# A change to a kernel

A Trainium2 kernel in Tile for eight cores. Each change is traced through the code before it is run; then its result is given, and at the end why.

## The inputs

From the reference program:

~~~python
kernel_name = 'mk_perceiver_d1_seqx_r8_58e566'
~~~

The reference program's inputs, by name, type and shape, before any split over the cores:

~~~text
x: bfloat16 [32, 64, 256]
ctx_2048: bfloat16 [32, 1601, 256]
L0_xattn_wq: bfloat16 [256, 256]
L0_xattn_bq: bfloat16 [256]
L0_xattn_wkv: bfloat16 [512, 256]
L0_xattn_bkv: bfloat16 [512]
L0_xattn_wp: bfloat16 [256, 256]
L0_xattn_bp: bfloat16 [256]
L0_attn_x_proj_w: bfloat16 [160, 256]
L0_attn_dt_proj_w: bfloat16 [256, 128]
L0_attn_dt_proj_b: bfloat16 [256]
L0_attn_A_log: bfloat16 [256, 16]
L0_attn_D_param: bfloat16 [256]
L0_ffn_gate_w: bfloat16 [64, 256]
L0_ffn_w_gate: bfloat16 [64, 96, 256]
L0_ffn_w_up: bfloat16 [64, 96, 256]
L0_ffn_w_down: bfloat16 [64, 256, 96]
~~~

## The kernel

This version passes the check below.

~~~python
import numpy as np
import ml_dtypes
import concourse.bass as bass
import concourse.tile as tile
from concourse import mybir
BF = mybir.dt.bfloat16
F32 = mybir.dt.float32
AF = mybir.ActivationFunctionType
OP = mybir.AluOpType
AX = mybir.AxisListType
PSUM = bass.MemoryType.PSUM
MAGIC = 12582912.0
KEYS = 1601
KT = 13
def input_shard_spec():
    return {
        "x": (("core_a", "core_b", "hbm"), None, None),
        "ctx_2048": (("core_a", "core_b", "hbm"), None, None),
    }
def _consts():
    p = np.arange(128)
    ident = np.eye(128)
    mask4 = ((p[:, None] // 16) % 4 == np.arange(4)[None, :])
    red = (p[:, None] % 8 == np.arange(8)[None, :])
    tri = (p[:, None] < p[None, :])
    c = np.concatenate([ident, mask4, red, tri], axis=1).astype(np.float32)
    return c.astype(ml_dtypes.bfloat16)
def kernel(tc, ins, outs):
    nc = tc.nc
    P = {k.replace("L0_", ""): v for k, v in ins.items()}
    out = outs[0]
    from contextlib import ExitStack
    from itertools import chain, zip_longest
    def zip_gens(*gens):
        for _ in zip_longest(*gens):
            yield
    es = ExitStack()
    with es:
        ec = es.enter_context
        cp = ec(tc.tile_pool(name="const", bufs=1))
        wp_ = ec(tc.tile_pool(name="work", bufs=2))
        lp = ec(tc.tile_pool(name="late", bufs=2))
        att_es = ec(ExitStack())
        atp = att_es.enter_context(tc.tile_pool(name="att", bufs=1))
        sp = ec(tc.tile_pool(name="spsum", bufs=2, space=PSUM))
        mp = ec(tc.tile_pool(name="mpsum", bufs=2, space=PSUM))
        ap_ = ec(tc.tile_pool(name="apsum", bufs=2, space=PSUM))
        def misc(shape, dt=F32):
            return mp.tile(shape, dt, name="misc", tag="misc")
        nc.scalar.preload_act_table_set("natural_log_exp_and_others")
        eps = cp.tile([128, 1], F32, name="eps")
        nc.gpsimd.memset(eps[:], 1e-5)
        mhalf = cp.tile([128, 1], F32, name="mhalf")
        nc.gpsimd.memset(mhalf[:], -0.5)
        x_t = cp.tile([128, 2, 256], BF, name="x_t")
        for p in range(2):
            nc.sync.dma_start(x_t[:, p, :], P["x"][2 * p : 2 * p + 2].rearrange("b l d -> (b l) d"))
        wq_n = cp.tile([128, 2, 256], BF, name="wq_n")
        nc.sync.dma_start(wq_n[:], P["xattn_wq"].rearrange("(t p) d -> p t d", p=128))
        cst_d = nc.inline_tensor(_consts(), name="cst_tab")
        cst = cp.tile([128, 268], BF, name="cst")
        nc.sync.dma_start(cst[:], cst_d[:, :])
        ident = cst[:, 0:128]
        red = cst[:, 132:140]
        tri = cst[:, 140:268]
        mask4 = cp.tile([128, 4], F32, name="mask4")
        nc.vector.tensor_copy(mask4[:], cst[:, 128:132])
        lastk = cp.tile([4, 256], BF, name="lastk")
        nc.sync.dma_start(lastk[:], P["ctx_2048"][:, 1600, :])
        wkvT = cp.tile([128, 2, 512], BF, name="wkvT")
        nc.sync.dma_start_transpose(wkvT[:], P["xattn_wkv"][:, :])
        cT = []
        def load_ctx(b):
            cT.append(atp.tile([128, 2, 1616], BF, name=f"cT{b}", tag="cT", bufs=3))
            nc.sync.dma_start_transpose(cT[b][:, :, 0:1600], P["ctx_2048"][b, 0:1600, :])
        for b in range(3):
            load_ctx(b)
        wp_n = cp.tile([128, 2, 256], BF, name="wp_n")
        nc.gpsimd.dma_start(wp_n[:], P["xattn_wp"].rearrange("(t p) d -> p t d", p=128))
        col = cp.tile([128, 4, 2], BF, name="col")
        with nc.allow_non_contiguous_dma("small vectors"):
            nc.gpsimd.dma_start(col[:, 0, :], P["xattn_bq"].rearrange("(t p) -> p t", p=128))
            nc.gpsimd.dma_start(col[:, 1, :], P["attn_dt_proj_b"].rearrange("(t p) -> p t", p=128))
            nc.gpsimd.dma_start(col[:, 2, :], P["attn_D_param"].rearrange("(t p) -> p t", p=128))
        colf = cp.tile([128, 4, 2], F32, name="colf")
        nc.vector.tensor_copy(colf[:, 0:3, :], col[:, 0:3, :])
        bv_b = cp.tile([128, 256], BF, name="bv_b")
        nc.gpsimd.dma_start(bv_b[:], P["xattn_bkv"][256:512].partition_broadcast(128))
        bp_b = cp.tile([128, 256], BF, name="bp_b")
        nc.gpsimd.dma_start(bp_b[:], P["xattn_bp"][0:256].partition_broadcast(128))
        alog = cp.tile([128, 2, 16], BF, name="alog")
        nc.gpsimd.dma_start(alog[:], P["attn_A_log"].rearrange("(t p) n -> p t n", p=128))
        xpT = cp.tile([128, 2, 160], BF, name="xpT")
        nc.sync.dma_start_transpose(xpT[:], P["attn_x_proj_w"][:, :])
        dtpT = cp.tile([128, 1, 256], BF, name="dtpT")
        nc.sync.dma_start_transpose(dtpT[:], P["attn_dt_proj_w"][:, :])
        gwT = cp.tile([128, 2, 64], BF, name="gwT")
        nc.sync.dma_start_transpose(gwT[:], P["ffn_gate_w"][:, :])
        wgT = cp.tile([128, 2, 6144], BF, name="wgT")
        wuT = cp.tile([128, 2, 6144], BF, name="wuT")
        wdT = cp.tile([128, 2, 48, 128], BF, name="wdT")
        wg_f = P["ffn_w_gate"].rearrange("e f d -> (e f) d")
        wu_f = P["ffn_w_up"].rearrange("e f d -> (e f) d")
        def load_wd(t):
            wdN = cp.tile([128, 64, 96], BF, name="wdN", tag="wdN")
            nc.gpsimd.dma_start(wdN[:], P["ffn_w_down"][:, t * 128 : (t + 1) * 128, :].rearrange("e d f -> d e f"))
            return wdN
        wdN = load_wd(0)
        for s in range(4):
            if s == 2:
                nc.sync.dma_start_transpose(wdT[:, 0], wdN[:].rearrange("d e f -> d (e f)"))
                wdN = load_wd(1)
            nc.sync.dma_start_transpose(wgT[:, :, s * 1536 : (s + 1) * 1536], wg_f[s * 1536 : (s + 1) * 1536, :])
            nc.sync.dma_start_transpose(wuT[:, :, s * 1536 : (s + 1) * 1536], wu_f[s * 1536 : (s + 1) * 1536, :])
        nc.sync.dma_start_transpose(wdT[:, 1], wdN[:].rearrange("d e f -> d (e f)"))
        def ln_stats(src, name, r=slice(0, 128)):
            st = wp_.tile([128, 6], F32, name=f"st_{name}", tag="st")
            mv = wp_.tile([128, 2], F32, name=f"mv_{name}", tag="mv")
            nc.vector.bn_stats(st[r], src)
            nc.vector.bn_aggr(mv[r], st[r])
            return mv
        def ln_rstd(mv, r=slice(0, 128), on_act=True):
            if on_act:
                nc.scalar.activation(mv[r, 1:2], mv[r, 1:2], AF.Ln, bias=eps[r])
                nc.scalar.activation(mv[r, 1:2], mv[r, 1:2], AF.Exp, scale=-0.5)
            else:
                nc.gpsimd.tensor_tensor(mv[r, 1:2], mv[r, 1:2], eps[r], OP.add)
                nc.gpsimd.tensor_tensor(mv[r, 1:2], mv[r, 1:2], mhalf[r], OP.pow)
        def quant(src, name, dq, perm=False, r=slice(0, 128)):
            am = wp_.tile([128, 1], F32, name=f"am_{name}", tag="am")
            nc.vector.tensor_reduce(am[r], src, AX.X, OP.max, apply_absolute_value=True)
            s = wp_.tile([128, 1], F32, name=f"s_{name}", tag="qs")
            nc.vector.tensor_scalar(s[r], am[r], 1.0 / 127.0, 1e-8, OP.mult, OP.max)
            inv = wp_.tile([128, 1], F32, name=f"inv_{name}", tag="qinv")
            nc.vector.reciprocal(inv[r], s[r])
            y = wp_.tile([128, 256], F32, name=f"y_{name}", tag="qy")
            nc.vector.tensor_scalar(y[r], src, inv[r], MAGIC, OP.mult, OP.add)
            nc.vector.tensor_scalar(y[r], y[r], MAGIC + 127.0, MAGIC - 127.0, OP.min, OP.max)
            q = wp_.tile([128, 256], BF, name=f"q_{name}", tag="qq")
            if perm:
                nc.vector.tensor_scalar(
                    q[:].rearrange("p (h a d) -> p h a d", h=2, d=16), y[:].rearrange("p (a h d) -> p h a d", h=2, d=16),
                    MAGIC, s[:], OP.subtract, OP.mult,
                )
            elif dq:
                nc.vector.tensor_scalar(q[r], y[r], MAGIC, s[r], OP.subtract, OP.mult)
            else:
                nc.vector.tensor_scalar(q[r], y[r], MAGIC, None, OP.subtract)
            return q, s
        def transpose2(src, dst, r=slice(0, 128)):
            n = r.stop - r.start
            ps = misc([128, 2, n], BF)
            for t in range(2):
                nc.tensor.transpose(ps[:, t, :], src[r, t * 128 : (t + 1) * 128], ident[r, r])
            nc.vector.tensor_copy(dst, ps[:])
        xdT = cp.tile([128, 2, 256], BF, name="xdT")
        wqT = cp.tile([128, 2, 256], BF, name="wqT")
        wpT = cp.tile([128, 2, 256], BF, name="wpT")
        qbd = atp.tile([128, 2, 4, 4, 64], BF, name="qbd")
        def x_side(p):
            mv = ln_stats(x_t[:, p, :], f"x{p}")
            yield
            ln_rstd(mv)
            xn = wp_.tile([128, 256], F32, name="xn", tag="xn")
            nc.vector.tensor_scalar(xn[:], x_t[:, p, :], mv[:, 0:1], mv[:, 1:2], OP.subtract, OP.mult)
            yield
            q, _ = quant(xn[:], f"x{p}", True)
            yield
            transpose2(q, xdT[:, :, p * 128 : (p + 1) * 128])
            yield
        def w_side(src, dst, name, perm):
            for p in range(2):
                q, _ = quant(src[:, p, :], f"{name}{p}", True, perm=perm)
                yield
                transpose2(q, dst[:, :, p * 128 : (p + 1) * 128])
                yield
        bqm = cp.tile([128, 2, 4], F32, name="bqm")
        for t in range(2):
            nc.gpsimd.tensor_tensor(bqm[:, t, :], mask4[:], colf[:, 0, t : t + 1].to_broadcast([128, 4]), OP.mult)
        def q_side(p):
            for t in range(2):
                ps = misc([128, 128])
                for k in range(2):
                    nc.tensor.matmul(
                        ps[:], wqT[:, k, t * 128 : (t + 1) * 128], xdT[:, k, p * 128 : (p + 1) * 128], start=(k == 0), stop=(k == 1)
                    )
                for h in range(4):
                    o_ = qbd[:, t, 2 * p : 2 * p + 2, h, :]
                    i_ = ps[:].rearrange("p (b q) -> p b q", b=2)
                    if t == 1 and p == 0:
                        nc.scalar.activation(o_, i_, AF.Identity, scale=mask4[:, h : h + 1], bias=bqm[:, t, h : h + 1])
                    else:
                        nc.vector.tensor_scalar(o_, i_, colf[:, 0, t : t + 1], mask4[:, h : h + 1], OP.add, OP.mult)
                yield
        lastTs = cp.tile([128, 2, 4], BF, name="lastTs")
        def last_keys():
            lastT = misc([128, 2, 4], BF)
            for t in range(2):
                nc.tensor.transpose(lastT[:, t, :], lastk[:, t * 128 : (t + 1) * 128], ident[0:4, 0:4])
            nc.vector.tensor_copy(lastTs[:], lastT[:])
            for b in range(3):
                nc.vector.tensor_copy(cT[b][:, :, 1600:1601], lastTs[:, :, b : b + 1])
        def run(*gens):
            for g in gens:
                for _ in g:
                    pass
        asel = cp.tile([128, 2, 16, 16, 8], BF, name="asel")
        diagD = cp.tile([128, 2, 128], BF, name="diagD")
        rsel = cp.tile([128, 16, 16, 8], BF, name="rsel")
        xbc = cp.tile([128, 2, 2, 16, 8], BF, name="xbc")
        x1 = [cp.tile([128, 256], F32, name=f"x1_{p}") for p in range(2)]
        x2 = x1
        def scan_consts():
            for p in range(2):
                nc.gpsimd.tensor_tensor(x1[p][:], x_t[:, p, :], bp_b[:], OP.add)
            aneg = cp.tile([128, 2, 16], F32, name="aneg")
            nc.scalar.activation(aneg[:], alog[:], AF.Exp)
            anb = cp.tile([128, 2, 16], BF, name="anb")
            nc.gpsimd.tensor_scalar(anb[:], aneg[:], -1.0, None, OP.mult)
            for t in range(2):
                nc.gpsimd.tensor_tensor(
                    asel[:, t],
                    ident.rearrange("p (g j) -> p g j", j=8).unsqueeze(2).to_broadcast([128, 16, 16, 8]),
                    anb[:, t, :].unsqueeze(1).unsqueeze(3).to_broadcast([128, 16, 16, 8]),
                    OP.mult,
                )
            nc.gpsimd.tensor_copy(rsel[:], ident.rearrange("p (g j) -> p g j", j=8).unsqueeze(2).to_broadcast([128, 16, 16, 8]))
            for k in range(2):
                nc.gpsimd.tensor_copy(
                    xbc[:, k], xpT[:, k, 128:160].rearrange("p (i n) -> p i n", i=2).unsqueeze(3).to_broadcast([128, 2, 16, 8])
                )
            for t in range(2):
                nc.gpsimd.tensor_scalar(diagD[:, t, :], ident, colf[:, 2, t : t + 1], None, OP.mult)
        vt = [atp.tile([128, KT, 16, 17], BF, name=f"vt{i}") for i in range(2)]
        kts = [atp.tile([128, 2, KEYS], BF, name=f"kts{i}") for i in range(2)]
        for i in range(2):
            nc.gpsimd.memset(vt[i][:, :, :, 16:17], 1.0)
        def evac(dst, src, act):
            if act:
                nc.scalar.copy(dst, src)
            else:
                nc.vector.tensor_copy(dst, src)
        def kproj(b, c0, t, act=False):
            n = min(512, KEYS - c0)
            ps = misc([128, 512])
            for k in range(2):
                nc.tensor.matmul(
                    ps[:, :n], wkvT[:, k, t * 128 : (t + 1) * 128], cT[b][:, k, c0 : c0 + n], start=(k == 0), stop=(k == 1)
                )
            evac(kts[b % 2][:, t, c0 : c0 + n], ps[:, :n], act)
        def vproj(b, k0, act=False):
            v_ = vt[b % 2]
            ps = misc([128, 2, 256])
            nk = min(2, KT - k0)
            for i in range(nk):
                kn = min(128, KEYS - (k0 + i) * 128)
                for k in range(2):
                    nc.tensor.matmul(
                        ps[:kn, i, :], cT[b][:, k, (k0 + i) * 128 : (k0 + i) * 128 + kn], wkvT[:, k, 256:512], start=(k == 0), stop=(k == 1)
                    )
            if nk == 2:
                evac(v_[:, k0 : k0 + 2, :, 0:16], ps[:].rearrange("p i (h d) -> p i h d", d=16), act)
            else:
                nc.vector.tensor_copy(v_[:kn, k0, :, 0:16], ps[:kn, 0, :].rearrange("p (h d) -> p h d", d=16))
        def kv_units(b):
            u = []
            for c in range(4):
                u += [(kproj, b, c * 512, 0), (kproj, b, c * 512, 1), (vproj, b, 4 * c)]
                if c < 3:
                    u.append((vproj, b, 4 * c + 2))
            return u
        def scores(i):
            b, k = divmod(i, KT)
            kt_ = kts[b % 2]
            kn = min(128, KEYS - k * 128)
            s = sp.tile([128, 2, 2, 256], F32, name="s", tag="s")
            for t in range(2):
                for r in range(2):
                    nc.tensor.matmul(
                        s[:kn, r, t, :],
                        kt_[64 * r : 64 * r + 64, t, k * 128 : k * 128 + kn],
                        qbd[64 * r : 64 * r + 64, t, b].rearrange("p h q -> p (h q)"),
                        start=True, stop=True, tile_position=(64 * r, 0),
                    )
            return s
        def weights(i, s):
            kn = min(128, KEYS - (i % KT) * 128)
            e = atp.tile([128, 2, 2, 256], BF, name="e", tag="e", bufs=3)
            nc.scalar.activation(e[:kn], s[:kn], AF.Exp, scale=0.25)
            return e
        def values(i, e, o_ps):
            b, k = divmod(i, KT)
            kn = min(128, KEYS - k * 128)
            for hp in range(8):
                t, r, h2 = hp // 4, (hp % 4) // 2, hp % 2
                nc.tensor.matmul(
                    o_ps[:, hp, :],
                    e[:kn, r, t, h2 * 128 : h2 * 128 + 128],
                    vt[b % 2][:kn, k, 2 * hp : 2 * hp + 2, :].rearrange("p h d -> p (h d)"),
                    start=(k == 0 and hp == 0), stop=(k == KT - 1), skip_group_check=True,
                )
        o_tok = [cp.tile([128, 2, 8, 16], F32, name=f"o_tok{p}") for p in range(2)]
        def normalize(b, o_ps):
            j = b % 2
            rec = wp_.tile([128, 8], F32, name="rec", tag="rec")
            for h2 in range(2):
                r = slice(64 * h2, 64 * h2 + 64)
                nc.vector.reciprocal(rec[r], o_ps[r, :, 16 + 17 * h2])
                nc.vector.tensor_tensor(
                    o_tok[b // 2][64 * j : 64 * j + 64, h2], o_ps[r, :, 17 * h2 : 17 * h2 + 16],
                    rec[r].unsqueeze(2).to_broadcast([64, 8, 16]), OP.mult,
                )
        def post_attn(p, r):
            o = o_tok[p]
            nc.gpsimd.tensor_tensor(o[r], o[r], bv_b[r].rearrange("p (a h d) -> p h a d", h=2, d=16), OP.add)
            q, s = quant(o[r].rearrange("p a h d -> p (a h d)"), f"o{p}_{r.start}", False, r=r)
            yield
            yield
            yield
            oT = wp_.tile([128, 2, 128], BF, name="oT", tag="oT")
            transpose2(q, oT[:, :, r], r)
            yield
            ps = misc([128, 256])
            for k in range(2):
                nc.tensor.matmul(ps[r], oT[:, k, r], wpT[:, k, :], start=(k == 0), stop=(k == 1))
            nc.vector.scalar_tensor_tensor(x1[p][r], ps[r], s[r], x1[p][r], OP.mult, OP.add)
            yield
        def mamba(p, r, tail=False):
            n = r.stop - r.start
            ng = 512 // n
            nm = f"{p}_{r.start}"
            mv = ln_stats(x1[p][r], f"m{nm}", r)
            yield
            ln_rstd(mv, r, on_act=not tail)
            xm = wp_.tile([128, 256], BF, name="xm", tag="xm")
            nc.vector.tensor_scalar(xm[r], x1[p][r], mv[r, 0:1], mv[r, 1:2], OP.subtract, OP.mult)
            yield
            yield
            xmT = wp_.tile([128, 2, n], BF, name="xmT", tag="xmT")
            transpose2(xm, xmT[:], r)
            yield
            dl = misc([128, 3, n])
            for k in range(2):
                nc.tensor.matmul(dl[:, 0, :], xpT[:, k, 0:128], xmT[:, k, :], start=(k == 0), stop=(k == 1))
            for i in range(2):
                for k in range(2):
                    nc.tensor.matmul(dl[:, 1 + i, :], xbc[:, k, i].rearrange("p n j -> p (n j)"), xmT[:, k, :], start=(k == 0), stop=(k == 1))
            bcs = wp_.tile([128, 3, n], BF, name="bcs", tag="bcs")
            nc.vector.tensor_copy(bcs[:], dl[:])
            yield
            dtp = misc([128, 2, n])
            for t in range(2):
                nc.tensor.matmul(dtp[:, t, :], dtpT[:, 0, t * 128 : (t + 1) * 128], bcs[:, 0, :], start=True, stop=True)
            z = wp_.tile([128, 2, n], F32, name="z", tag="z")
            for t in range(2):
                nc.vector.tensor_scalar(z[:, t, :], dtp[:, t, :], colf[:, 1, t : t + 1], None, OP.add)
            za = wp_.tile([128, 2, n], F32, name="za", tag="za")
            nc.vector.scalar_tensor_tensor(za[:], z[:], -1.0, z[:], OP.mult, OP.min)
            yield
            if tail:
                nc.scalar.preload_act_table_set("natural_log_exp_and_others")
            nc.scalar.activation(za[:], za[:], AF.Exp)
            nc.scalar.activation(za[:], za[:], AF.Ln, bias=1.0)
            dt_ = wp_.tile([128, 2, n], BF, name="dt", tag="dt")
            nc.vector.scalar_tensor_tensor(dt_[:], z[:], 0.0, za[:], OP.max, OP.add)
            dtx = wp_.tile([128, 2, n], BF, name="dtx", tag="dtx")
            nc.vector.tensor_tensor(dtx[:], dt_[:], xmT[:], OP.mult)
            yield
            y_ps = ap_.tile([128, 512], F32, name="y_ps", tag="acc")
            for t in range(2):
                nc.tensor.matmul(y_ps[r, t * 128 : (t + 1) * 128], xmT[:, t, :], diagD[:, t, :], start=(t == 0), stop=False, skip_group_check=True)
            pend = None
            for t in range(2):
                for c in range(16 // (2 * ng)):
                    ab = lp.tile([128, 2 * ng, n], F32, name="ab", tag="ab")
                    bx = lp.tile([128, 2 * ng, n], BF, name="bx", tag="bx")
                    for i in range(2):
                        g0 = (c * 2 + i) * ng
                        sl = slice(i * ng, (i + 1) * ng)
                        da = misc([128, ng, n])
                        for g in range(ng):
                            nc.tensor.matmul(da[:, g, :], asel[:, t, g0 + g].rearrange("p n j -> p (n j)"), dt_[:, t, :], start=True, stop=True)
                        nc.scalar.activation(ab[:, sl, :], da[:], AF.Exp)
                        dx = misc([128, ng, n])
                        for g in range(ng):
                            nc.tensor.matmul(dx[:, g, :], rsel[:, g0 + g].rearrange("p n j -> p (n j)"), dtx[:, t, :], start=True, stop=True)
                        nc.vector.tensor_tensor(bx[:, sl, :], dx[:], bcs[:, 1, :].unsqueeze(1).to_broadcast([128, ng, n]), OP.mult)
                        yield
                    nc.gpsimd.memset(ab[:].rearrange("p g (b l) -> p g b l", l=64)[:, :, :, 0:1], 0.0)
                    hs = lp.tile([128, 2 * ng, n], BF, name="hs", tag="hs")
                    nc.vector.tensor_tensor_scan(
                        hs[:].rearrange("p g l -> p (g l)"), ab[:].rearrange("p g l -> p (g l)"), bx[:].rearrange("p g l -> p (g l)"), 0.0, OP.mult, OP.add
                    )
                    hc = hs
                    (nc.vector if tail else nc.gpsimd).tensor_tensor(hc[:], hs[:], bcs[:, 2, :].unsqueeze(1).to_broadcast([128, 2 * ng, n]), OP.mult)
                    if pend is not None:
                        pend()
                    def emit_y(t=t, c=c, hc=hc):
                        for g in range(2 * ng):
                            c0 = t * 128 + (c * 2 * ng + g) * 8
                            nc.tensor.matmul(y_ps[r, c0 : c0 + 8], hc[:, g, :], red, start=False, stop=(c0 == 248), skip_group_check=True)
                    pend = emit_y
                    yield
            for _ in range(1 if tail else 4):
                yield
            pend()
            nc.vector.tensor_tensor(x2[p][r], x1[p][r], y_ps[r, 0:256], OP.add)
            yield
        fin = cp.tile([128, 2, 256], BF, name="fin")
        w_d = nc.dram_tensor("w_rows", [2, 64, 128], BF)
        wreps = {}
        def router(p, tail=False):
            mv = ln_stats(x2[p][:], f"f{p}")
            yield
            ln_rstd(mv, on_act=not tail)
            x3 = wp_.tile([128, 256], BF, name="x3", tag="x3")
            nc.vector.tensor_scalar(x3[:], x2[p][:], mv[:, 0:1], mv[:, 1:2], OP.subtract, OP.mult)
            yield
            x3T = cp.tile([128, 2, 128], BF, name=f"x3T{p}")
            transpose2(x3, x3T[:])
            yield
            lg = misc([128, 64])
            for k in range(2):
                nc.tensor.matmul(lg[:], x3T[:, k, :], gwT[:, k, :], start=(k == 0), stop=(k == 1))
            ls = wp_.tile([128, 64], F32, name="ls", tag="ls")
            nc.vector.tensor_copy(ls[:], lg[:])
            m8 = wp_.tile([128, 8], F32, name="m8", tag="m8")
            nc.vector.max(m8[:], ls[:])
            nm = wp_.tile([128, 1], F32, name="nm", tag="nm")
            nc.vector.tensor_scalar(nm[:], m8[:, 0:1], -1.0, None, OP.mult)
            rep = wp_.tile([128, 64], F32, name="rep", tag="rep")
            nc.vector.match_replace(rep[:], m8[:], ls[:], -3.0e38)
            mk = wp_.tile([128, 64], F32, name="mk", tag="mk")
            nc.vector.tensor_tensor(mk[:], rep[:], ls[:], OP.not_equal)
            yield
            ex = wp_.tile([128, 64], F32, name="ex", tag="ex")
            es_ = wp_.tile([128, 1], F32, name="es", tag="es")
            if tail:
                nc.scalar.preload_act_table_set("natural_log_exp_and_others")
            nc.scalar.activation(ex[:], ls[:], AF.Exp, bias=nm[:], accum_out=es_[:])
            rs = wp_.tile([128, 1], F32, name="rs", tag="rs")
            nc.vector.reciprocal(rs[:], es_[:])
            w = wp_.tile([128, 64], BF, name="w", tag="w")
            nc.vector.scalar_tensor_tensor(w[:], ex[:], rs[:], mk[:], OP.mult, OP.mult)
            yield
            wps = misc([64, 128], BF)
            nc.tensor.transpose(wps[:], w[:], ident)
            wT = wp_.tile([64, 128], BF, name="wT", tag="wT")
            nc.vector.tensor_copy(wT[:], wps[:])
            nc.sync.dma_start(w_d[p], wT[:])
            wrep = cp.tile([128, 16, 3, 128], BF, name=f"wrep{p}", tag="wdN")
            rows = w_d[p].rearrange("(m k) t -> k m t", k=4)
            for c in range(3):
                cut = 96 - 32 * c
                for k, q0, q1 in ((c, 0, cut), (c + 1, cut, 128)):
                    nc.sync.dma_start(wrep[q0:q1, :, c, :], rows[k].partition_broadcast(q1 - q0))
            wreps[p] = (x3T, wrep[:].rearrange("p m c t -> p (m c) t"))
            yield
        def moe(p):
            x3T, wrep = wreps[p]
            acc = ap_.tile([128, 512], F32, name="acc", tag="acc")
            pend = None
            for c in range(12):
                gu = sp.tile([128, 2, 4, 128], F32, name="gu", tag="s")
                for i in range(4):
                    f0 = (c * 4 + i) * 128
                    for m, wt in enumerate((wgT, wuT)):
                        for k in range(2):
                            nc.tensor.matmul(gu[:, m, i, :], wt[:, k, f0 : f0 + 128], x3T[:, k, :], start=(k == 0), stop=(k == 1))
                    if i == 1:
                        yield
                sg = ep.tile([128, 4, 128], BF, name="sg", tag="sg")
                nc.scalar.activation(sg[:], gu[:, 0], AF.Silu)
                h1 = ep.tile([128, 4, 128], BF, name="h1", tag="h1")
                nc.vector.tensor_tensor(h1[:], gu[:, 1], sg[:], OP.mult)
                h2 = ep.tile([128, 4, 128], BF, name="h2", tag="h2")
                nc.vector.tensor_tensor(h2[:], h1[:], wrep[:, 4 * c : 4 * c + 4, :], OP.mult)
                if pend is not None:
                    pend()
                def down(c=c, h2=h2):
                    for i in range(4):
                        f = c * 4 + i
                        nc.tensor.matmul(acc[:, 0:256], h2[:, i, :], wdT[:, :, f, :], start=(f == 0), stop=(f == 47))
                pend = down
                yield
            pend()
            nc.vector.tensor_tensor(fin[:, p, :], acc[:, 0:256], x2[p][:], OP.add)
            yield
        lo, hi = slice(0, 64), slice(64, 128)
        last_keys()
        kv0 = [u + (n % 2 == 0,) for n, u in enumerate(kv_units(0))]
        xs, ws = x_side(0), w_side(wq_n, wqT, "wq", False)
        for n, _ in enumerate(zip_gens(xs, ws)):
            if 1 <= n < 4:
                kv0[n - 1][0](*kv0[n - 1][1:3], *kv0[n - 1][3:])
        run(q_side(0))
        scan_consts()
        active = [chain(x_side(1), q_side(1), w_side(wp_n, wpT, "wp", True))]
        def adv():
            for g in list(active):
                if next(g, 0) == 0:
                    active.remove(g)
        total = 4 * KT
        sc = {}
        with tc.manual_schedule(engines={mybir.EngineType.PE, mybir.EngineType.Activation}):
            sc[0] = scores(0)
            o_ps = None
            pending = kv0[3:]
            late_units = []
            for i in range(total):
                b, k = divmod(i, KT)
                if k == 0:
                    o_ps = ap_.tile([128, 8, 34], F32, name="o_ps", tag="acc")
                    nxt = [u + (n % 4 == 3,) for n, u in enumerate(kv_units(b + 1))] if b < 3 else []
                if i + 1 < total:
                    sc[i + 1] = scores(i + 1)
                e = weights(i, sc.pop(i))
                todo = nxt[len(nxt) * k // KT : len(nxt) * (k + 1) // KT]
                if pending:
                    late_units += todo
                    todo, pending = pending[:2], pending[2:]
                elif late_units:
                    todo = todo + late_units[:1]
                    late_units = late_units[1:]
                for u in todo:
                    u[0](*u[1:])
                adv()
                values(i, e, o_ps)
                if i == KT - 1:
                    load_ctx(3)
                    nc.vector.tensor_copy(cT[3][:, :, 1600:1601], lastTs[:, :, 3:4])
                if k == KT - 1 and b < 3:
                    normalize(b, o_ps)
                    p, r = b // 2, (lo, hi)[b % 2]
                    active.append(chain(post_attn(p, r), mamba(p, r), router(0) if b == 1 else ()))
            normalize(3, o_ps)
            while len(active) > 1:
                adv()
            att_es.close()
            ep = ec(tc.tile_pool(name="moe", bufs=3, reuse_waits="tile"))
            m0 = moe(0)
            active += [m0, chain(post_attn(1, hi), mamba(1, hi, True), router(1, True))]
            while active:
                adv()
            run(moe(1))
        every = ep.tile([128, 8, 512], BF, name="every", bufs=1)
        with tc.collective(replica_groups=[list(range(8))], shared_outs=[every[:]], sems=1) as cc:
            (recv,) = cc.sems
            inc = cc.remote_dma_broadcast_einops(every[:], fin[:].rearrange("p t d -> p (t d)"), remote_sem=recv, repeat="R p f -> S p R f")
            cc.wait_inc(recv, inc, acquire=[every[:]])
        of = out.rearrange("(r t b) l d -> r t (b l) d", r=8, t=2)
        for t in range(2):
            nc.sync.dma_start(of[:, t].rearrange("r p d -> p r d"), every[:, :, t * 256 : (t + 1) * 256])
~~~

## The check

Each version is built for the chip and then run in the instruction-level simulator with its race detector on. The run must end, and the outputs must be finite and agree with the reference within bounds. A version can fail by a data race, a semaphore race, a deadlock, NaN or inf, wrong values, a read of memory that it has not written, or a refusal by the build. The simulator fills memory that was never written with NaN and refuses most reads of bytes that still belong to an earlier tile. Tile gives a tile its slot at its first write; tiles of one tag take their slots in the order in which the code first writes them, while other ready work may be reordered; a deadlock over slots is found when the kernel is built.

## Change 1, to the kernel above

~~~diff
--- before.py
+++ after.py
@@ -315,8 +315,6 @@
             nc.gpsimd.tensor_tensor(o[r], o[r], bv_b[r].rearrange("p (a h d) -> p h a d", h=2, d=16), OP.add)
             q, s = quant(o[r].rearrange("p a h d -> p (a h d)"), f"o{p}_{r.start}", False, r=r)
             yield
-            yield
-            yield
             oT = wp_.tile([128, 2, 128], BF, name="oT", tag="oT")
             transpose2(q, oT[:, :, r], r)
             yield
@@ -334,7 +332,6 @@
             ln_rstd(mv, r, on_act=not tail)
             xm = wp_.tile([128, 256], BF, name="xm", tag="xm")
             nc.vector.tensor_scalar(xm[r], x1[p][r], mv[r, 0:1], mv[r, 1:2], OP.subtract, OP.mult)
-            yield
             yield
             xmT = wp_.tile([128, 2, n], BF, name="xmT", tag="xmT")
             transpose2(xm, xmT[:], r)
@@ -392,7 +389,7 @@
                         hs[:].rearrange("p g l -> p (g l)"), ab[:].rearrange("p g l -> p (g l)"), bx[:].rearrange("p g l -> p (g l)"), 0.0, OP.mult, OP.add
                     )
                     hc = hs
-                    (nc.vector if tail else nc.gpsimd).tensor_tensor(hc[:], hs[:], bcs[:, 2, :].unsqueeze(1).to_broadcast([128, 2 * ng, n]), OP.mult)
+                    (nc.vector if (t == 1 and c == 16 // (2 * ng) - 1) else nc.gpsimd).tensor_tensor(hc[:], hs[:], bcs[:, 2, :].unsqueeze(1).to_broadcast([128, 2 * ng, n]), OP.mult)
                     if pend is not None:
                         pend()
                     def emit_y(t=t, c=c, hc=hc):
@@ -401,8 +398,7 @@
                             nc.tensor.matmul(y_ps[r, c0 : c0 + 8], hc[:, g, :], red, start=False, stop=(c0 == 248), skip_group_check=True)
                     pend = emit_y
                     yield
-            for _ in range(1 if tail else 4):
-                yield
+            yield
             pend()
             nc.vector.tensor_tensor(x2[p][r], x1[p][r], y_ps[r, 0:256], OP.add)
             yield
@@ -450,13 +446,15 @@
             nc.sync.dma_start(w_d[p], wT[:])
             wrep = cp.tile([128, 16, 3, 128], BF, name=f"wrep{p}", tag="wdN")
             rows = w_d[p].rearrange("(m k) t -> k m t", k=4)
-            for c in range(3):
-                cut = 96 - 32 * c
-                for k, q0, q1 in ((c, 0, cut), (c + 1, cut, 128)):
-                    nc.sync.dma_start(wrep[q0:q1, :, c, :], rows[k].partition_broadcast(q1 - q0))
+            for m in (0, 2, 4, 10) if tail else (0, 4):
+                m1 = min(16, m + 2 if m < 4 else m + 6) if tail else (4 if m == 0 else 16)
+                for c in range(3):
+                    cut = 96 - 32 * c
+                    for k, q0, q1 in ((c, 0, cut), (c + 1, cut, 128)):
+                        nc.sync.dma_start(wrep[q0:q1, m:m1, c, :], rows[k, m:m1].partition_broadcast(q1 - q0))
             wreps[p] = (x3T, wrep[:].rearrange("p m c t -> p (m c) t"))
             yield
-        def moe(p):
+        def moe(p, mul):
             x3T, wrep = wreps[p]
             acc = ap_.tile([128, 512], F32, name="acc", tag="acc")
             pend = None
@@ -471,10 +469,10 @@
                         yield
                 sg = ep.tile([128, 4, 128], BF, name="sg", tag="sg")
                 nc.scalar.activation(sg[:], gu[:, 0], AF.Silu)
-                h1 = ep.tile([128, 4, 128], BF, name="h1", tag="h1")
+                h1 = ep.tile([128, 4, 128], BF, name="h1", tag="h1", bufs=8)
                 nc.vector.tensor_tensor(h1[:], gu[:, 1], sg[:], OP.mult)
                 h2 = ep.tile([128, 4, 128], BF, name="h2", tag="h2")
-                nc.vector.tensor_tensor(h2[:], h1[:], wrep[:, 4 * c : 4 * c + 4, :], OP.mult)
+                mul.tensor_tensor(h2[:], h1[:], wrep[:, 4 * c : 4 * c + 4, :], OP.mult)
                 if pend is not None:
                     pend()
                 def down(c=c, h2=h2):
@@ -486,13 +484,13 @@
             pend()
             nc.vector.tensor_tensor(fin[:, p, :], acc[:, 0:256], x2[p][:], OP.add)
             yield
-        lo, hi = slice(0, 64), slice(64, 128)
+        full = slice(0, 128)
         last_keys()
-        kv0 = [u + (n % 2 == 0,) for n, u in enumerate(kv_units(0))]
+        kv0 = kv_units(0)
         xs, ws = x_side(0), w_side(wq_n, wqT, "wq", False)
         for n, _ in enumerate(zip_gens(xs, ws)):
-            if 1 <= n < 4:
-                kv0[n - 1][0](*kv0[n - 1][1:3], *kv0[n - 1][3:])
+            if n >= 1 and n - 1 < 6:
+                kv0[n - 1][0](*kv0[n - 1][1:], True)
         run(q_side(0))
         scan_consts()
         active = [chain(x_side(1), q_side(1), w_side(wp_n, wpT, "wp", True))]
@@ -501,11 +499,10 @@
                 if next(g, 0) == 0:
                     active.remove(g)
         total = 4 * KT
-        sc = {}
         with tc.manual_schedule(engines={mybir.EngineType.PE, mybir.EngineType.Activation}):
-            sc[0] = scores(0)
+            sc = {0: scores(0)}
             o_ps = None
-            pending = kv0[3:]
+            pending = [u + (n % 2 == 0,) for n, u in enumerate(kv0[n + 1 if n < 5 else 6 :])]
             late_units = []
             for i in range(total):
                 b, k = divmod(i, KT)
@@ -524,25 +521,28 @@
                     late_units = late_units[1:]
                 for u in todo:
                     u[0](*u[1:])
-                adv()
+                if i < 2 * KT or i % 2 or b == 3:
+                    adv()
                 values(i, e, o_ps)
                 if i == KT - 1:
                     load_ctx(3)
                     nc.vector.tensor_copy(cT[3][:, :, 1600:1601], lastTs[:, :, 3:4])
                 if k == KT - 1 and b < 3:
                     normalize(b, o_ps)
-                    p, r = b // 2, (lo, hi)[b % 2]
-                    active.append(chain(post_attn(p, r), mamba(p, r), router(0) if b == 1 else ()))
+                    if b == 1:
+                        active.append(chain(post_attn(0, full), mamba(0, full), router(0)))
             normalize(3, o_ps)
-            while len(active) > 1:
-                adv()
-            att_es.close()
-            ep = ec(tc.tile_pool(name="moe", bufs=3, reuse_waits="tile"))
-            m0 = moe(0)
-            active += [m0, chain(post_attn(1, hi), mamba(1, hi, True), router(1, True))]
             while active:
                 adv()
-            run(moe(1))
+        att_es.close()
+        ep = ec(tc.tile_pool(name="moe", bufs=3, reuse_waits="tile"))
+        with tc.manual_schedule(engines={mybir.EngineType.Activation}):
+            m0 = moe(0, nc.gpsimd)
+            c1 = chain(post_attn(1, full), mamba(1, full, True))
+            for _ in range(8):
+                next(m0)
+                next(c1)
+            run(c1, m0, router(1, True), moe(1, nc.vector))
         every = ep.tile([128, 8, 512], BF, name="every", bufs=1)
         with tc.collective(replica_groups=[list(range(8))], shared_outs=[every[:]], sems=1) as cc:
             (recv,) = cc.sems
~~~

### Trace

**Step 1, the hunks in order.**
- `post_attn`, `mamba`: yields removed. No buffers touched.
- `hc` multiply: VectorE only for the last (t, c), GpSimd otherwise. Tags `hs`, `bcs`.
- Pre-`pend()` wait: one yield in every case.
- `router`: the `wrep` loads split by ranges of m. Tag `wdN`, DRAM `w_rows`.
- `moe(p, mul)`: `h1` gets bufs=8; `h2` runs on the engine passed in.
- `lo, hi` becomes `full`. `kv0` loses its act flags, and the prologue condition changes.
- `sc` dict moved. `pending` becomes an enumerate over `kv0[n + 1 if n < 5 else 6 :]`.
- `adv()` made conditional. One 128-row chain for p=0; p=1 is handled after the loop.
- `att_es.close()` and the `moe` pool move out of the first manual schedule. A second schedule holds Activation only.

**Step 2, mamba with `full`.** n=128 and ng=4. The `da` tile is [128,4,128] F32, 2048 B, one bank. `dl` is 1536 B and `dtp` 1024 B. `ab` is [128,8,128], 1024 elements as before ([128,16,64] then). The c loop runs 16//8=2 trips, with g0 = 0, 4, 8, 12. `emit_y` gives c0 = t*128+(c*8+g)*8, whose last value is 128+120=248, so the `stop` test is met once. The memset pattern with l=64 zeroes both batch starts in 128 columns, so the scan does not leak from one batch to the next.

**Step 3, `hc` engine.** `hs` and `bcs` are SBUF tiles, so either engine may read them. The Trainium skill's PSUM page bars GpSimd from PSUM, and no PSUM operand appears here. `hc` is read by the `emit_y` matmuls through tracked tiles.

**Step 4, `wrep` coverage.** Tail: m=0 gives 0:2, m=2 gives 2:4, m=4 gives 4:10, m=10 gives min(16,16), so 10:16. Non-tail: 0:4 and 4:16. All 16 m are written in each of three c, and the partition cuts are unchanged. Could `wrep1` deadlock on the single `wdN` slot held by `wrep0`? `run(c1, m0, router(1, True), moe(1, nc.vector))` emits all of m0's reads of `wrep0` before the router writes `wrep1`, so the release does not depend on anything later.

**Step 5, `moe` and the interleave.** `h1`, `wrep` and `h2` are SBUF, so GpSimd may take the multiply. `h1` adds five slots of 1 KiB to a pool opened after `att` closes, which is small growth. c1 yields 3 times in `post_attn` and at least 6 times in `mamba` before `y_ps`, so eight `next` calls do not exhaust it. m0 yields twice per c, 24 times plus the final one. The `acc` tag has two slots: m0's `acc` takes one and `y_ps` the other, and `o_ps` of b=3 is freed by `normalize(3, o_ps)`.

**Step 6, order of the p chains.** `normalize(0)` and `normalize(1)` fill both halves of `o_tok[0]` before b=1 appends `post_attn(0, full)`. `normalize(2)` and `normalize(3)` fill `o_tok[1]` before c1 begins. `while active: adv()` drains the chain, so `wreps[0]` exists when `moe(0, nc.gpsimd)` first runs its body.

**Step 7, the prologue units.** `x_side` yields four times: stats, `xn`, quant, transpose. `w_side` yields twice per p, four times in all. `zip_gens` therefore yields four times, and n runs 0, 1, 2, 3. The guard `n >= 1 and n - 1 < 6` passes for n=1, 2, 3 and emits `kv0[0]`, `kv0[1]` and `kv0[2]`. The arguments fit: `kproj(0,0,0,True)`, `kproj(0,0,1,True)`, `vproj(0,0,True)`. After the loop n is 3.

**Step 8, the `pending` slice.** Which n does `kv0[n + 1 if n < 5 else 6 :]` use? The first iterable of a list comprehension is evaluated in the enclosing scope, so it is the loop's leftover 3; no line of `kernel` between the two rebinds n. The slice is `kv0[4:]`. Three units were emitted, but four are skipped. The old line was `kv0[3:]`.

**Step 9, the missing unit.** `kv_units(0)` begins with `kproj(0,0,0)`, `kproj(0,0,1)`, `vproj(0,0)`, `vproj(0,2)`. So `kv0[3]` is `vproj(0, 2)`, the writer of `vt[0][:, 2:4, :, 0:16]`. Could another line write those bytes? The memset writes only column 16: `vt[i][:, :, :, 16:17]`. `nxt` for b=0 is `kv_units(1)`, which writes `vt[1]`. The units that write `vt[0]` again are `kv_units(2)`, emitted during b=1, after all reads for b=0. `late_units` takes only from `todo` of `nxt`. Nothing closes the gap.

**Step 10, the reader.** At i=2, `values(2, e, o_ps)` multiplies by `vt[0][:128, 2, 2*hp:2*hp+2, :]`, columns 0 to 15 included. `vt` comes from the bufs=1 `att` pool, which opens fresh, with `vt0` in its own tag, so no earlier tile supplied those bytes. The simulator holds NaN there. i=3 reads tile 3 likewise. If the read were let through, `o_ps` for batch 0 would carry NaN into `normalize(0)`.

**Step 11, remaining units.** The 11 pending units go two per step. `kv0[4]` and `kv0[5]` at i=0 cover keys 512–1023 before `scores(4)`, and `vproj(0,4)` comes at i=1, before `values(4)`. Only k=2 and k=3 lack data.

**Step 12, forecast.** The only fault found is certain on every schedule: a read of never-written `vt[0]` at the third key tile. It should be met as an unwritten read. No build refusal or slot cycle was found ahead of it.

Verdict before the run: it reads memory that it has not written, or goes out of bounds (chance of passing: 3 in 100).

### Result

The version read memory that it had not written, or went out of bounds.

~~~text
concourse.bass_interp.WorkerFailure: Worker process crashed during simulation: 1 (exit code 1), 2 (exit code 1), 3 (exit code 1), 4 (exit code 1), 5 (exit code 1), 6 (exit code 1), 7 (exit code 1), 8 (exit code 1)
Worker 1 raised RuntimeError: Attempt to read data for sbuf tensor vt0_190 (id: 43) accessed memory that's partially uninitialized
(The other workers' errors are in this exception's `raised`, and on stderr.)
~~~

## Trying a fix

Steps 8 to 10 found this fault. The message's `vt0_190` (id 43) is `vt[0]`; "partially uninitialized" fits, since column 16 was set while tiles 2 and 3 had no writer: the leftover n is 3, `kv0[4:]` drops `kv0[3]`, `vproj(0, 2)`. The slice must start at the count emitted.

~~~diff
--- before.py
+++ after.py
@@ -503,5 +503,5 @@
             sc = {0: scores(0)}
             o_ps = None
-            pending = [u + (n % 2 == 0,) for n, u in enumerate(kv0[n + 1 if n < 5 else 6 :])]
+            pending = [u + (n % 2 == 0,) for n, u in enumerate(kv0[min(n, 6) :])]
             late_units = []
             for i in range(total):
~~~

With the leftover n at 3, the slice is `kv0[3:]`: 12 units, which with the three emitted make all 15. `vproj(0, 2)` comes at i=0, before `values(2, e, o_ps)`; two units per step end at i=5, each ahead of its reader. No tag is added. The remaining risk is a fault in the later interleave of `m0` and `c1`, which the early read may have hidden; the counts of slots there hold. Chance of passing: 90 in 100.

The patched version passed the check.

The run confirms that the missing unit was the fault and that it hid no second one which this check sees; the patched version was not run on a chip. The patch cures the fault: the start of the slice now equals the count of units issued. It gives up no part of the change. No hunk was tested alone, so the pass proves none of them by itself.

## Why change 1 failed

The rule comes from the code: a unit issued neither by the prologue nor by `pending` is issued nowhere, so the slice must start at the number of units already issued. After the loop that number is the leftover n itself, since n = 0 issues none. Before the change the fixed pair `if 1 <= n < 4` and `kv0[3:]` kept the two in step. The message names the tensor, so that `values(2, e, o_ps)` was the reader is likely. A chip would be harmed too, by the code (not run): batch 0 would take the values of 256 keys from whatever bytes SBUF held.

The trace in hindsight. The forecast was right, and by the true cause. Steps 7 to 10 decided it, and they hold. In step 11 the recount agrees: `kv_units` gives 4 + 4 + 4 + 3 = 15 units, `kv0[4:]` leaves 11, and `kv0[6]`, which is `vproj(0,4)`, does come at i=1. The failing run reached the simulator, so the build, which finds a deadlock over slots, had found none: that bears out the slot arguments of steps 4 and 5. The patched version passed, which fits step 12's finding of one fault only.

To carry over. When a work list is split between a loop and a later slice that reuses the loop variable, count the trips and check that the first index of the slice equals the number of units already issued.
